# Reordering of the last four block steps across Pool, ScalarE, VectorE and TensorE, with the final GELU moved to other PSUM and SBUF space

A Trainium2 kernel in raw Bass, reviewed for correctness before it was run.

## The reference

~~~python
import numpy as np
import jax
import jax.numpy as jnp
def _softmax(x, axis=-1):
    return jax.nn.softmax(x, axis=axis)
def _gelu(x):
    return jax.nn.gelu(x, approximate=True)
def _silu(x):
    return jax.nn.silu(x)
def _sigmoid(x):
    return jax.nn.sigmoid(x)
def _layernorm(x, axis=-1, eps=1e-05):
    m = jnp.mean(x, axis=axis, keepdims=True)
    v = jnp.var(x, axis=axis, keepdims=True)
    return (x - m) / jnp.sqrt(v + eps)
def _scatter_add(tgt, idx, src, axis=0):
    return tgt.at[idx].add(src)
def _segment_sum(src, seg, n):
    return jax.ops.segment_sum(src, seg, n)
kernel_name = 'mk_recurrent_d1_jaxref_r8_4da4af'
def setup_inputs(seed: int=0):
    np.random.seed(seed)
    _w = jnp.asarray
    def _L0_attn_setup():
        import jax, jax.numpy as jnp
        import numpy as np
        B, S, D, L = (4, 256, 128, 4)
        def _retention(x, wkqv):
            d = x.shape[-1]
            k, q, v = jnp.split(x @ wkqv, 3, axis=-1)
            qkt = jnp.einsum('bid,bjd->bij', q, k) / jnp.sqrt(jnp.float32(d))
            s = x.shape[1]
            row_norm = 1.0 + jnp.sqrt(jnp.arange(s, dtype=x.dtype))[None, :, None]
            r = jnp.tril(qkt) / row_norm
            denom = jnp.clip(jnp.abs(r.sum(-1, keepdims=True)), 1.0, None)
            r = r / denom
            return jnp.einsum('bij,bjd->bid', r, v)
        def _groupnorm1(y, g, b, eps=1e-05):
            mu = y.mean(axis=(1, 2), keepdims=True)
            var = y.var(axis=(1, 2), keepdims=True)
            return (y - mu) / jnp.sqrt(var + eps) * g + b
        def _layernorm(y, g, b, eps=1e-05):
            mu = y.mean(-1, keepdims=True)
            var = y.var(-1, keepdims=True)
            return (y - mu) / jnp.sqrt(var + eps) * g + b
        key = jax.random.key(seed)
        ks = jax.random.split(key, 6)
        w = lambda k, shape: jax.random.normal(k, shape, jnp.float32) * 0.02
        return {'x': jax.random.normal(ks[0], (B, S, D), jnp.float32), 'Wkqv': w(ks[1], (L, D, 3 * D)), 'Wm1': w(ks[2], (L, D, 2 * D)), 'bm1': jnp.zeros((L, 2 * D), jnp.float32), 'Wm2': w(ks[3], (L, D, D)), 'bm2': jnp.zeros((L, D), jnp.float32), 'gn_g': jnp.ones((L, D), jnp.float32), 'gn_b': jnp.zeros((L, D), jnp.float32), 'Wf1': w(ks[4], (L, D, 2 * D)), 'bf1': jnp.zeros((L, 2 * D), jnp.float32), 'Wf2': w(ks[5], (L, 2 * D, D)), 'bf2': jnp.zeros((L, D), jnp.float32), 'ln_g': jnp.ones((L, D), jnp.float32), 'ln_b': jnp.zeros((L, D), jnp.float32)}
    _L0_attn_in = _L0_attn_setup()
    def _L0_ffn_setup():
        import jax, jax.numpy as jnp
        import numpy as np
        NUM_EXPERTS = 8
        N_EMBD = 128
        D_FF = 4 * N_EMBD
        B, S = (4, 256)
        key = jax.random.key(seed)
        ks = jax.random.split(key, 6)
        x = jax.random.normal(ks[0], (B, S, N_EMBD), dtype=jnp.float32)
        gate_w = jax.random.normal(ks[1], (N_EMBD, NUM_EXPERTS), dtype=jnp.float32) * 0.02
        w1 = jax.random.normal(ks[2], (NUM_EXPERTS, N_EMBD, D_FF), dtype=jnp.float32) * 0.02
        b1 = jnp.zeros((NUM_EXPERTS, D_FF), dtype=jnp.float32)
        w2 = jax.random.normal(ks[3], (NUM_EXPERTS, D_FF, N_EMBD), dtype=jnp.float32) * 0.02
        b2 = jnp.zeros((NUM_EXPERTS, N_EMBD), dtype=jnp.float32)
        return {'x': x, 'gate_w': gate_w, 'w1': w1, 'b1': b1, 'w2': w2, 'b2': b2}
    _L0_ffn_in = _L0_ffn_setup()
    _d = {'L0_attn_x': _L0_attn_in['x'], 'L0_attn_Wkqv': _L0_attn_in['Wkqv'], 'L0_attn_Wm1': _L0_attn_in['Wm1'], 'L0_attn_bm1': _L0_attn_in['bm1'], 'L0_attn_Wm2': _L0_attn_in['Wm2'], 'L0_attn_bm2': _L0_attn_in['bm2'], 'L0_attn_gn_g': _L0_attn_in['gn_g'], 'L0_attn_gn_b': _L0_attn_in['gn_b'], 'L0_attn_Wf1': _L0_attn_in['Wf1'], 'L0_attn_bf1': _L0_attn_in['bf1'], 'L0_attn_Wf2': _L0_attn_in['Wf2'], 'L0_attn_bf2': _L0_attn_in['bf2'], 'L0_attn_ln_g': _L0_attn_in['ln_g'], 'L0_attn_ln_b': _L0_attn_in['ln_b'], 'L0_ffn_gate_w': _L0_ffn_in['gate_w'], 'L0_ffn_w1': _L0_ffn_in['w1'], 'L0_ffn_b1': _L0_ffn_in['b1'], 'L0_ffn_w2': _L0_ffn_in['w2'], 'L0_ffn_b2': _L0_ffn_in['b2']}
    _x0 = _d['L0_attn_x']
    _d['L0_attn_x'] = jax.random.normal(jax.random.fold_in(jax.random.key(seed), 1), (8, 512, 128), dtype=_x0.dtype)
    del _x0
    return _d
def reference(L0_attn_x, L0_attn_Wkqv, L0_attn_Wm1, L0_attn_bm1, L0_attn_Wm2, L0_attn_bm2, L0_attn_gn_g, L0_attn_gn_b, L0_attn_Wf1, L0_attn_bf1, L0_attn_Wf2, L0_attn_bf2, L0_attn_ln_g, L0_attn_ln_b, L0_ffn_gate_w, L0_ffn_w1, L0_ffn_b1, L0_ffn_w2, L0_ffn_b2):
    def _L0_attn_ref(x, Wkqv, Wm1, bm1, Wm2, bm2, gn_g, gn_b, Wf1, bf1, Wf2, bf2, ln_g, ln_b):
        import jax, jax.numpy as jnp
        import numpy as np
        B, S, D, L = (4, 256, 128, 4)
        def _retention(x, wkqv):
            d = x.shape[-1]
            k, q, v = jnp.split(x @ wkqv, 3, axis=-1)
            qkt = jnp.einsum('bid,bjd->bij', q, k) / jnp.sqrt(jnp.float32(d))
            s = x.shape[1]
            row_norm = 1.0 + jnp.sqrt(jnp.arange(s, dtype=x.dtype))[None, :, None]
            r = jnp.tril(qkt) / row_norm
            denom = jnp.clip(jnp.abs(r.sum(-1, keepdims=True)), 1.0, None)
            r = r / denom
            return jnp.einsum('bij,bjd->bid', r, v)
        def _groupnorm1(y, g, b, eps=1e-05):
            mu = y.mean(axis=(1, 2), keepdims=True)
            var = y.var(axis=(1, 2), keepdims=True)
            return (y - mu) / jnp.sqrt(var + eps) * g + b
        def _layernorm(y, g, b, eps=1e-05):
            mu = y.mean(-1, keepdims=True)
            var = y.var(-1, keepdims=True)
            return (y - mu) / jnp.sqrt(var + eps) * g + b
        def block(h, p):
            wk, w1, b1, w2, b2, gg, gb, wf1, bf1_, wf2, bf2_, lg, lb = p
            r = _retention(h, wk)
            m = r @ w1 + b1
            a, gate = jnp.split(m, 2, axis=-1)
            m = a * jax.nn.silu(gate) @ w2 + b2
            m = _groupnorm1(m, gg, gb)
            y = m + h
            f = jax.nn.gelu(y @ wf1 + bf1_, approximate=False) @ wf2 + bf2_
            return (_layernorm(f + y, lg, lb), None)
        params = (Wkqv, Wm1, bm1, Wm2, bm2, gn_g, gn_b, Wf1, bf1, Wf2, bf2, ln_g, ln_b)
        out, _ = jax.lax.scan(block, x, params)
        return out
    def _L0_ffn_ref(x, gate_w, w1, b1, w2, b2):
        import jax, jax.numpy as jnp
        import numpy as np
        NUM_EXPERTS = 8
        N_EMBD = 128
        D_FF = 4 * N_EMBD
        B, S = (4, 256)
        Bb, Ss, D = x.shape
        x_flat = x.reshape(-1, D)
        router_logits = x_flat @ gate_w
        router_probs = jax.nn.softmax(router_logits, axis=-1)
        expert_idx = jnp.argmax(router_probs, axis=-1)
        expert_w = jnp.take_along_axis(router_probs, expert_idx[:, None], axis=1)[:, 0]
        out = jnp.zeros_like(x_flat)
        for e in range(NUM_EXPERTS):
            h = jax.nn.gelu(x_flat @ w1[e] + b1[e], approximate=False)
            y = h @ w2[e] + b2[e]
            sel = expert_idx == e
            out = out + jnp.where(sel, expert_w, 0.0)[:, None] * y
        return out.reshape(Bb, Ss, D)
    x = L0_attn_x
    xn = _layernorm(x, axis=-1)
    s = _L0_attn_ref(xn, L0_attn_Wkqv, L0_attn_Wm1, L0_attn_bm1, L0_attn_Wm2, L0_attn_bm2, L0_attn_gn_g, L0_attn_gn_b, L0_attn_Wf1, L0_attn_bf1, L0_attn_Wf2, L0_attn_bf2, L0_attn_ln_g, L0_attn_ln_b)
    g = _silu(_L0_ffn_ref(xn, L0_ffn_gate_w, L0_ffn_w1, L0_ffn_b1, L0_ffn_w2, L0_ffn_b2))
    x = x + s * g
    return x
_drawn_inputs = setup_inputs
def setup_inputs(seed=0):
    import zlib
    import numpy as np
    out = dict(_drawn_inputs(seed))
    spreads = {'L0_attn_bm1': (0.0, 0.8),
     'L0_attn_bm2': (0.0, 0.583),
     'L0_attn_gn_g': (1.0, 0.6),
     'L0_attn_gn_b': (0.0, 0.8),
     'L0_attn_bf1': (0.0, 0.8),
     'L0_attn_bf2': (0.0, 0.8),
     'L0_attn_ln_g': (1.0, 0.6),
     'L0_attn_ln_b': (0.0, 0.8),
     'L0_ffn_b1': (0.0, 0.8),
     'L0_ffn_b2': (0.0, 0.8)}
    factors = {'L0_attn_Wkqv': 8.0,
     'L0_attn_Wm1': 8.0,
     'L0_attn_Wm2': 8.0,
     'L0_attn_Wf1': 8.0,
     'L0_attn_Wf2': 8.0,
     'L0_ffn_gate_w': 5.782,
     'L0_ffn_w1': 8.0,
     'L0_ffn_w2': 8.0}
    for name, (base, spread) in spreads.items():
        noise = np.random.default_rng([zlib.crc32(name.encode()), seed]).standard_normal(out[name].shape)
        drawn = base * np.exp(spread * noise) if base else spread * noise
        out[name] = jnp.asarray(drawn.astype(out[name].dtype))
    for name, factor in factors.items():
        out[name] = (out[name] * factor).astype(out[name].dtype)
    return out
~~~

## The kernel before

This version passed the check below.

Parts that the change does not touch are left out, as marked.

~~~python
import concourse.bass as bass
from concourse import mybir
from contextlib import ExitStack
def retention_moe_kernel(nc, x, Wkqv, Wm1, bm1, Wm2, bm2, gn_g, gn_b, Wf1, bf1, Wf2, bf2, ln_g, ln_b,
                         gate_w, w1, b1, w2, b2, row_floor, out):
    f32 = mybir.dt.float32
    f32r = mybir.dt.float32r
    i32 = mybir.dt.int32
    u32 = mybir.dt.uint32
    ALU = mybir.AluOpType
    ACT = mybir.ActivationFunctionType
    AX = mybir.AxisListType.X
    B, S, D = x.shape
    L = Wkqv.shape[0]
    E, FF = w1.shape[0], w1.shape[2]
    P = 128
    C = S // P
    KF = FF // P
    NT = B * C
    TOK = B * S
    SLOT_TILES = (TOK + E * (P - 1)) // P
    H1 = D + 1
    ROW = D + 3
    EPS = 1e-5
    TILE_LAG = 2
    TILES = SLOT_TILES
    TURNS = TILES + TILE_LAG
    RING = 5
    assert D == P and KF == C and B == 2 * L and TILES == 39
    x_slots = nc.dram_tensor("x_slots", [TILES * P, ROW], f32, kind="Internal").ap()
    y_rows = nc.dram_tensor("y_rows", [TOK + TILES * P, D], f32, kind="Internal").ap()
    ctx = ExitStack()
    with ctx:
        def sb(name, shape, dt=f32):
            return ctx.enter_context(nc.sbuf_tensor(name, shape, dt))
        def sem(name):
            return ctx.enter_context(nc.semaphore(name))
        pair = ctx.enter_context(nc.psum_tensor("pair", [P, 2, 512], f32))
        bank = {k: ctx.enter_context(nc.psum_tensor(f"bank{k}", [P, 512], f32)) for k in range(2, 8)}
# ... lines 40 to 43 left out
        moe_w1 = sb("moe_w1", [P, E, FF + KF])
        moe_w2 = sb("moe_w2", [P, E, KF, D])
        moe_b2 = sb("moe_b2", [P, E, D])
        next_m = sb("next_m", [P, L, D])
        all_w = sb("all_w", [P, L, 2, 2 * D], f32r)
        all_w2 = sb("all_w2", [P, L, D])
        all_f1 = sb("all_f1", [P, L, 2 * D])
        f1_parts = sb("f1_parts", [P, L, 2, 2 * D], f32r)
        all_f2 = sb("all_f2", [P, L, 2, D])
        all_lg = sb("all_lg", [P, L, D])
        all_lb = sb("all_lb", [P, L, D])
        NPAR = 9
        WHOLE_FROM = 2.0 ** 23
# ... lines 57 to 77 left out
        y_sb = sb("y_sb", [P, 2, S])
        G_sb = sb("G_sb", [P, 2, S])
        zhat = sb("zhat", [P, 2, C, D])
        rs1 = sb("rs1", [P, C])
# ... lines 82 to 90 left out
        x_ve = sb("x_ve", [P, NT])
        x_rs = sb("x_rs", [P, NT])
        x_nb = sb("x_nb", [P, NT])
        gs_st = sb("gs_st", [P, 2, 6])
        gs_mv = sb("gs_mv", [P, 2])
        gs = sb("gs", [P, 2])
        gn_m = sb("gn_m", [P, 2])
        gn_nv = sb("gn_nv", [P, 1])
        gn_ve = sb("gn_ve", [P, 1])
        gn_rs = sb("gn_rs", [P, 1])
        gn_sc = sb("gn_sc", [P, 1])
        gn_d = sb("gn_d", [P, 1])
        gn_bi = sb("gn_bi", [P, 1])
        table_of = sb("table_of", [P, 4])
        eps_sb = sb("eps_sb", [P, 1])
        last_w = sb("last_w", [P, 2 * D])
        uT_sb = sb("uT_sb", [P, S])
        ln_sd = sb("ln_sd", [P, C])
        NROWS = 10 * L
        R_BM1, R_BM2, R_GG, R_GB, R_BF1, R_BF2, R_LG, R_LB = (L * k for k in (0, 2, 3, 4, 5, 7, 8, 9))
        rows = sb("rows", [NROWS, P])
        rowsT = sb("rowsT", [P, NROWS])
        scratch = moe_w2[:, :, :, :].rearrange("p e k d -> p (e k d)")
        wkqv_sb = scratch[:, 0:3 * L * D].rearrange("p (l f) -> p l f", l=L)
        w_whole = [wkqv_sb[:, l, 0:2 * D] for l in range(L - 1)] + [last_w[:, :]]
        wm1_sb = scratch[:, 3 * L * D:5 * L * D].rearrange("p (l f) -> p l f", l=L)
        wT_sb = [scratch[:, (5 * L + 3 * i) * D:(5 * L + 3 * i + 3) * D] for i in range(2)]
        fill = scratch[:, (5 * L + 6) * D:(5 * L + 6) * D + H1]
        b1_rows = sb("b1_rows", [E * KF, P])
        fill_info = sb("fill_info", [P, TILES, 2])
        TE = NT * E
        r_lg = sb("r_lg", [P, NT, E])
        r_a = sb("r_a", [P, NT, E])
        r_c = sb("r_c", [P, NT, E])
        r_oh = sb("r_oh", [P, NT, E])
        r_tot = sb("r_tot", [P, E, NT])
        r_cum = sb("r_cum", [P, E, NT])
# ... lines 128 to 181 left out
        gn_chain, gn_var, gn_rstd, gn_affine = sem("gn_chain"), sem("gn_var"), sem("gn_rstd"), sem("gn_affine")
        gn_done, y_done, G_done = sem("gn_done"), sem("y_done"), sem("G_done")
        z_half, part_made = sem("z_half"), sem("part_made")
        uT_split, y_high, y_split = sem("uT_split"), sem("y_high"), sem("y_split")
# ... lines 186 to 196 left out
        const_late, out_stored = sem("const_late"), sem("out_stored")
        gn_late, p_gl, p_nb = sem("gn_late"), sem("p_gl"), sem("p_nb")
        out_seeded, out_done = sem("out_seeded"), sem("out_done")
        block = ctx.enter_context(nc.Block())
# ... lines 201 to 211 left out
        LB = L * B
        LAG = 3
        PARTS = [("w", 0), ("f1", 0)] + [("w", l) for l in range(1, L)] + [("f1", l) for l in range(1, L)]
        def parts_made(what, l):
            return 2 * (PARTS.index((what, l)) + 1)
        EARLY, LATE = range(2)
        PLACES = [(s, place) for s in range(B, LB) for place in (EARLY, LATE) if (s, place) != (B, EARLY)][:TURNS]
# ... lines 219 to 242 left out
        def xT_bank(b):
            return pair[:, b % 2, :] if b < L else bank[2 + b % 2][:, :]
        def f1_bank(n, k):
            return bank[5 if n >= NO_TILES - 1 and k == 0 else 3 + k]
# ... lines 247 to 254 left out
        LAST_LAYER = LB - B
        NO_TILES = PLACES[-1][0] + 1
        ENDING = LB - 3
        assert NO_TILES <= ENDING
        LAST = LB - 1
        ENDING_B = ENDING % B
        SILU = (0, 1, 5, 2, 7, 6, 4, 3)
        SCALED = (0, 1, 2, 3)
        WEIGHED = (("scale", 5), ("scale", 6), ("scale", 7), ("bias", 7), ("bias", 6), ("bias", 5), ("x", 6), ("x", 7))
        AHEAD = B // 2
        HALF = S // 2
        @block.sync
        def _(sp):
# ... lines 268 to 277 left out
            for v, r in ((bm1.rearrange("l (k p) -> (l k) p", p=P), R_BM1), (bm2, R_BM2), (gn_g, R_GG),
                         (gn_b, R_GB), (bf1.rearrange("l (k p) -> (l k) p", p=P), R_BF1), (bf2, R_BF2),
                         (ln_g, R_LG), (ln_b, R_LB)):
                sp.dma_start(rows[r:r + v.shape[0], :], v).then_inc(rows_in, 16)
            sp.dma_start(all_f1[:, :, :], Wf1.rearrange("l p f -> p l f")).then_inc(f1_in, 16)
            sp.dma_start(floor_sb[:, :], row_floor).then_inc(floor_in, 16)
            sp.dma_start(b1_rows[:, :], b1.rearrange("e (k p) -> (e k) p", p=P)).then_inc(bias1_in, 16)
# ... lines 285 to 325 left out
            for b in range(B):
                sp.dma_start(y_tok[:, b, :].rearrange("p (c d) -> p c d", c=C),
                             y_rows[b * S:(b + 1) * S, :].rearrange("(c p) d -> p c d", p=P)).then_inc(y_in[b], 16)
            def store(b, tokens, finished):
                sp.wait_ge(dve_out, finished)
                sp.dma_start(out[b, tokens].rearrange("(c p) d -> p c d", p=P),
# ... lines 332 to 338 left out
        def _(pool):
# ... lines 340 to 389 left out
            SCATTERS = {2: (5, 1, 4), 3: (1, 1, 3), 4: (1, 1, 3), 5: (1, 1, 3), 6: (1, 2, 3), 7: (1, 0, 0)}
# ... lines 391 to 431 left out
            def scale(b):
# ... lines 433 to 435 left out
                pool.tensor_tensor(y, y, htok[:, b * C:(b + 1) * C, 0:D], ALU.mult).then_inc(e_mul, 1)
            def store(b):
                if b == 0:
                    pool.wait_ge(out_seeded, 16)
# ... lines 440 to 467 left out
            def ln_shifts(n):
# ... lines 469 to 472 left out
                pool.tensor_scalar(ln_nb[:, b, :], ln_nb[:, b, :], -1.0, None, ALU.mult).then_inc(ln_shift, 1)
            def gn_pow(n):
                pool.wait_ge(gn_var, n + 1)
                pool.tensor_tensor(gn_rs[:, :], gn_ve[:, :], half_neg[:, 0:1], ALU.pow).then_inc(gn_rstd, 1)
# ... lines 477 to 491 left out
            def step(l, t):
# ... lines 493 to 504 left out
                if s >= 1:
                    gn_pow(s - 1)
                if first and t == 1:
                    offsets()
# ... lines 509 to 524 left out
                pool.wait_ge(yt_weighed, i + 1)
                pool.indirect_dma_start(y_rows[:, :],
                                        bass.IndirectOffsetOnAxis(ap=slot_info[:, i, 0:1].bitcast(i32), axis=0),
                                        yt[ring(i)][:, :], None).then_inc(yt_out[ring(i)], 16)
            def ending():
                scale(0)
                gn_pow(28)
                store(0)
                ln_pow(27, 3)
                ln_shifts(27)
                scale(1)
                store(1)
                scale(2)
                rows_scale(27)
                gn_pow(29)
                rows_shift(27)
                weigh_scale()
                weigh_bias()
                ln_pow(28, 4)
                ln_shifts(28)
                scale(3)
                store(2)
                gn_pow(30)
                store(3)
                scale_ahead()
                shift_ahead()
                gn_pow(31)
                ln_pow(29, 5)
                store(4)
                store(5)
                ln_pow(30, 6)
            for s in range(NO_TILES + 1):
                step(s // B, s % B)
                if s == 0:
                    split_f1(0)
                    for l in range(1, L):
                        split_w(l)
                    choose_expert()
            ending()
        @block.scalar
        def _(act):
            act.dma_start(wkqv_sb, Wkqv.rearrange("l p f -> p l f")).then_inc(kqv_in, 16)
            act.dma_start(gate_sb[:, :], gate_w).then_inc(gate_in, 16)
            def normalised_inputs():
                for b in range(B + 1):
                    if b < B:
                        act.wait_ge(x_shift, b + 1)
                        for c in range(C - 1):
# ... lines 573 to 586 left out
            def tile_gelu(j):
                if j is not None and 1 <= j <= TILES:
# ... lines 589 to 591 left out
                    for k in range(KF):
                        last = act.activation(h_T[:, k * P:(k + 1) * P], bank[5][:, k * P:(k + 1) * P], ACT.Gelu,
                                              bias=w1_t[ring(i)][:, FF + k:FF + k + 1])
                    last.then_inc(h_done, 1)
# ... lines 596 to 624 left out
            def gate_silu(n):
                act.wait_ge(pe_g, n + 1)
                act.wait_ge(act_done, n)
                column = R_BM1 + 2 * (n // B) + 1
                act.activation(th_sb[:, :], bank[3][:, :], ACT.Silu, bias=rowsT[:, column:column + 1]).then_inc(th_done, 1)
            def gelu(l, t):
                if w := at(l, t, 2, B, LB):
                    n, b, li = w
                    if n == 0:
                        act.wait_ge(fb_done, 1)
                    if n == B:
                        act.wait_ge(fb_done, 2)
                    for i, k in enumerate(halves(l, t)):
                        act.wait_ge(pe_f1, n * 2 + i + 1)
                        act.activation(G_sb[:, k, :], f1_bank(n, k)[:, :], ACT.Gelu,
                                       bias=all_par[:, li, F_B + k:F_B + k + 1]).then_inc(G_done, 1)
            def last_gelu(half):
                part = slice(half * HALF, (half + 1) * HALF)
                act.wait_ge(pe_f1, 2 * LAST + half + 1)
                for k in range(2):
                    done = act.activation(G_sb[:, k, part], bank[5 - half][:, k * HALF:(k + 1) * HALF], ACT.Gelu,
                                          bias=all_par[:, L - 1, F_B + k:F_B + k + 1])
                done.then_inc(G_done, 1)
            def centre_shift(n):
                act.wait_ge(gn_chain, gn_steps(n, 1))
                act.activation(gn_d[:, :], gn_m[:, 0:1], ACT.Identity, bias=all_par[:, L - 1, W2_B:W2_B + 1], scale=-1.0)\
                    .then_inc(gn_late, 1)
            def affine(n):
                act.wait_ge(gn_rstd, n + 1)
                act.wait_ge(y_done, n)
                act.activation(gn_sc[:, :], gn_rs[:, :], ACT.Copy, scale=all_par[:, L - 1, GN_G:GN_G + 1]).then_inc(gn_late, 1)
                act.wait_ge(gn_late, 2 * (n - NO_TILES + 1))
                act.activation(gn_bi[:, :], gn_d[:, :], ACT.Identity, bias=all_par[:, L - 1, GN_B:GN_B + 1],
                               scale=gn_sc[:, :]).then_inc(gn_affine, 1)
            def shifted(n, part):
                act.wait_ge(gn_affine, n + 1)
                act.activation(y_sb[:, n % 2, part], hT[:, n % B, part], ACT.Identity, bias=gn_bi[:, :]).then_inc(gn_done, 1)
            def last_deviation(half):
                chunks = slice(half * C // 2, (half + 1) * C // 2)
# ... lines 664 to 673 left out
            def queries(l, t):
                if w := at(l, t, 0, B, LB):
                    act.wait_ge(pe_q, w[0] + 1)
                    act.activation(q_sb[:, :], pair[:, 0, :], ACT.Copy).then_inc(q_done, 1)
            def group_sums(n, li):
                act.wait_ge(pe_w2, n + 1)
# ... lines 680 to 690 left out
            def step(l, t):
# ... lines 692 to 711 left out
                tile_gelu(turn(l, t, EARLY))
                gelu(l, t)
                w = at(l, t, 3, B, LB)
                if w and w[0] < LAST_LAYER:
# ... lines 716 to 738 left out
            def ending():
                queries(*late(30, 0))
                residual(*late(28, 1))
                gate(*late(29, 1))
                table(ACT.Gelu, 0)
                gelu(*late(28, 2))
                table(ACT.Silu, 1)
                group_sums(29, L - 1)
                u_whole(30)
                queries(*late(31, 0))
                layernorm(*late(27, 3))
                silu(7)
                silu(6)
                gate_silu(30)
                centre_shift(29)
                affine(29)
                silu(4)
                shifted(29, slice(0, S))
                silu(3)
                u_whole(31)
                group_sums(30, L - 1)
                gate_silu(31)
                table(ACT.Gelu, 2)
                layernorm(*late(28, 3))
                gelu(*late(29, 2))
                centre_shift(30)
                affine(30)
                shifted(30, slice(0, S))
                gelu(*late(30, 2))
                centre_shift(31)
                affine(31)
                shifted(31, slice(0, HALF))
                shifted(31, slice(HALF, S))
                last_gelu(0)
                last_gelu(1)
                table(ACT.Sqrt, 3)
                last_deviation(0)
                last_deviation(1)
            normalised_inputs()
            steps(step, NO_TILES + 1)
            ending()
        @block.vector
        def _(dve):
            loaded = {}
            def ln_stats(k, chunks=range(C)):
                for c in chunks:
                    last = dve.bn_stats(ln_st[:, k % 2, c, :], z_bank(k, c // 2)[:, c * D:(c + 1) * D])
                last.then_inc(ln_chain, 1)
            def ln_moments(k):
                b = k % 2
                dve.wait_ge(ln_chain, 2 * k + 1)
                for c in range(C):
# ... lines 791 to 869 left out
            def later_biases():
# ... lines 871 to 873 left out
                dve.tensor_copy(moe_w1[:, :, FF:FF + KF], bank[5][:, 2 * L:2 * L + E * KF]
                                .rearrange("p (e k) -> p e k", k=KF)).then_inc(fb_done, 1)
            done = [0]
            def chain(inst):
                inst.then_inc(r_step, 1)
                done[0] += 1
                dve.wait_ge(r_step, done[0])
            def top_logit():
                dve.wait_ge(pe_gate, B)
# ... lines 883 to 919 left out
            def tokens(v, b):
                return v[:, b * C:(b + 1) * C, 0:D]
            def weigh(what, b):
                g, y = tokens(th_y, b), y_tok[:, b, :].rearrange("p (c d) -> p c d", c=C)
                k = WEIGHED.index((what, b))
# ... lines 925 to 961 left out
            def state_sums(n):
                dve.wait_ge(pe_S, n + 1)
                dve.tensor_copy(S_sb[:, 0, :], pair[:, 1, 0:H1]).then_inc(S_part, 1)
                for c in range(1, C - 1):
                    dve.wait_ge(S_part, n * (C - 2) + c)
# ... lines 967 to 1020 left out
            def last_sum_stats(half):
                dve.wait_ge(pe_w2, LAST + half + 1)
                last = dve.bn_stats(gs_st[:, half, :], pair[:, half, 0:HALF])
                if half:
                    last.then_inc(gs_chain, 1)
            def last_group_sums():
# ... lines 1027 to 1029 left out
                group_mean(LAST, k)
            def last_y(half):
                part = slice(half * HALF, (half + 1) * HALF)
                dve.wait_ge(gn_done, LAST + half + 1)
                dve.scalar_tensor_tensor(y_sb[:, LAST % 2, part], pair[:, half, 0:HALF], gn_sc[:, :],
                                         y_sb[:, LAST % 2, part], ALU.mult, ALU.add).then_inc(y_done, 1)
            def late_y(n):
                dve.wait_ge(gn_done, n + 1)
                dve.scalar_tensor_tensor(y_sb[:, n % 2, :], bank[6][:, :], gn_sc[:, :], y_sb[:, n % 2, :],
                                         ALU.mult, ALU.add).then_inc(y_done, 1)
            def split_u(l, t):
                if w := at(l, t, 0, B, LB):
                    dve.wait_ge(uT_done, w[0] + 1)
                    dve.tensor_tensor(uT_l[:, :], bank[2][:, :], uT_h[:, :], ALU.subtract).then_inc(uT_split, 1)
            def gn_moments(l, t):
                if w := at(l, t, 1, B, LB):
                    n, b, _ = w
# ... lines 1047 to 1054 left out
            def step(l, t):
# ... lines 1056 to 1092 left out
                if s == NO_TILES:
                    return
                for stage in ((gn_moments, z_stats, split_u) if first and 1 <= t < B - 1 else
                              (split_u, gn_moments, z_stats)):
                    stage(l, t)
                gn_shift(l, t)
# ... lines 1099 to 1111 left out
            def ending():
                gn_moments(*late(28, 1))
                split_u(*late(29, 0))
                gn_shift(*late(28, 1))
# ... lines 1116 to 1120 left out
                gate_tanh(29)
                gated(29)
                normalise_u(30)
                late_z_hat(27)
                weigh("scale", 5)
                gn_moments(*late(29, 1))
                state_sums(31)
                mask(31)
                weigh("scale", 6)
                weigh("scale", 7)
                gated(30)
                normalise_u(31)
                late_y(29)
                z_stats(*late(28, 2))
                z_moments(*late(28, 2))
                weigh("bias", 7)
                weigh("bias", 6)
                weigh("bias", 5)
                gated(31)
                late_z_hat(28)
                gn_moments(*late(30, 1))
                last_sum_stats(0)
                last_sum_stats(1)
                last_group_sums()
                late_y(30)
                z_stats(*late(29, 2))
                gn_moments(*late(31, 1))
                z_moments(*late(29, 2))
                centre(29)
                weigh("x", 6)
                finish(29, 1)
                last_y(0)
                last_y(1)
                z_stats(*late(30, 2))
                z_moments(*late(30, 2))
                weigh("x", 7)
                centre(30)
                last_stats(0)
                last_moments(0)
                finish(30, 2)
                last_stats(1)
                last_moments(1)
                last_rstd(0)
                centre(31, (0, 1))
                finish(31, 3, (0, 1))
                last_rstd(1)
                centre(31, (2, 3))
                finish(31, 4, (2, 3))
            def z_stats(l, t):
                if w := at(l, t, 2, B, LB):
                    dve.wait_ge(pe_z, w[0] + 1)
                    ln_stats(w[0])
            def z_moments(l, t):
                if w := at(l, t, 2, B, LB):
# ... lines 1175 to 1233 left out
        def _(pe):
            mm = nc.tensor.matmul
            pe.wait_ge(const_made, 7)
            def weights_T(l):
                need(pe, wT_done, l - 1)
                for j, part in enumerate((1, 0, 2)):
                    last = pe.transpose(bank[2 + l % 2][:, j * D:(j + 1) * D],
                                        wkqv_sb[:, l, part * D:(part + 1) * D], ident[:, :])
                last.then_inc(pe_wT, 1)
            def products(l):
                pe.wait_ge(wT_done, l + 1)
                need(pe, prod_done, l - 1)
                dst, src = bank[4 + l % 2], wT_sb[l % 2]
                mm(dst[:, 0:D], src[:, 0:D], src[:, D:2 * D], start=True, stop=True)
                mm(dst[:, D:3 * D], src[:, 2 * D:3 * D], wm1_sb[:, l, :], start=True, stop=True).then_inc(pe_prod, 1)
            def logits(b):
                pe.wait_ge(xT_done, b + 1)
# ... lines 1251 to 1254 left out
                last.then_inc(pe_gate, 1)
            def keep_warm(count, dst=bank[6]):
                for _ in range(count):
                    mm(dst[:, 0:2 * P], ident[:, :], ones[:, :], start=True, stop=True)
            def transposed_inputs():
                keep_warm(8)
                for b in range(B):
                    pe.wait_ge(xn_done, b + 1)
# ... lines 1263 to 1274 left out
                    if b == 0:
                        keep_warm(1)
                    if b == 1:
                        pe.wait_ge(gate_in, 16)
# ... lines 1279 to 1309 left out
            def tile_back(l, t, place):
# ... lines 1311 to 1316 left out
                for k in range(KF):
                    last = mm(bank[5][:, 0:D], h_T[:, k * P:(k + 1) * P],
                              moe_w2[:, bass.ds(e, 1), k, :].rearrange("p a d -> p (a d)"),
                              start=k == 0, stop=k == KF - 1)
                last.then_inc(pe_y, 1)
            def tile_front(l, t, place, gelu_read):
# ... lines 1323 to 1334 left out
                if j < TILES:
                    pe.wait_ge(xt_in[ring(j)], 16 * (rounds(j) + 1))
                    need(pe, xtT_done, j)
                    pe.wait_ge(G_done, gelu_read)
                    pe.transpose(bank[4][:, 0:P], xt[ring(j)][:, :], ident[:, :]).then_inc(pe_xt, 1)
            def bias_product(dst, layer):
                for k in range(2):
                    last = mm(dst[:, 2 * layer + k:2 * layer + k + 1], all_f1[:, layer, k * D:(k + 1) * D],
                              rowsT[:, R_BF2 + layer:R_BF2 + layer + 1], start=True, stop=True)
                return last
            def later_bias(t):
# ... lines 1346 to 1349 left out
                if t == 3 + L - 1:
                    pe.wait_ge(bias1_in, 16)
                    pe.transpose(bank[5][:, 2 * L:2 * L + E * KF], b1_rows[:, :], ident[0:E * KF, 0:E * KF])\
                        .then_inc(pe_fb, 1)
            def parts_product(dst, weights, cols, high, low, done):
                mm(dst[:, :], weights[:, 0, cols], high[:, :], start=True, stop=False)
                mm(dst[:, :], weights[:, 1, cols], high[:, :], start=False, stop=False)
                mm(dst[:, :], weights[:, 0, cols], low[:, :], start=False, stop=True).then_inc(done, 1)
            def gelu_first(l, t, i):
                if w := at(l, t, 2, B, LB):
# ... lines 1360 to 1365 left out
                    else:
                        pe.wait_ge(y_done, n + 1)
                    need(pe, G_done, 2 * n)
                    if k == 0 and n < NO_TILES - 1:
                        need(pe, gg_done, n + 2)
                    elif k == 0:
                        pe.wait_ge(yt_done, TILES)
                        need(pe, gn_chain, gn_steps(NO_TILES, 2) if n >= NO_TILES else 0)
                    else:
                        if l:
                            need(pe, xtT_done, turned(turns_before(l, t, LATE)))
                    cols = slice(k * D, (k + 1) * D)
                    if parted(l, t):
                        parts_product(f1_bank(n, k), f1_parts[:, li], cols, y_h, y_l, pe_f1)
                    else:
                        mm(f1_bank(n, k)[:, :], all_f1[:, li, cols], y_sb[:, n % 2, :], start=True, stop=True).then_inc(pe_f1, 1)
            def last_gelu_first(half):
                pe.wait_ge(y_done, LAST + half + 1)
                pe.wait_ge(G_done, 2 * LAST)
                for k in range(2):
                    last = mm(bank[5 - half][:, k * HALF:(k + 1) * HALF], all_f1[:, L - 1, k * D:(k + 1) * D],
                              y_sb[:, LAST % 2, half * HALF:(half + 1) * HALF], start=True, stop=True)
                last.then_inc(pe_f1, 1)
            def zhat_by_feature(l, t):
                w = at(l, t, 3, B, LB)
                if w and w[0] < LAST_LAYER:
                    n, b, _ = w
                    pe.wait_ge(z_done, n + 1)
                    for c in range(C):
                        last = pe.transpose(bank[7][:, c * P:(c + 1) * P], zhat[:, b % 2, c, :], ident[:, :])
                    last.then_inc(pe_zT, 1)
            def u_by_feature(l, t):
                if w := at(l, t, 0, B, LB):
                    n, b, _ = w
                    pe.wait_ge(u_done, n + 1)
                    need(pe, act_done, n)
                    for c in range(C):
                        last = pe.transpose(bank[2][:, c * P:(c + 1) * P], u_sb[:, c, :], ident[:, :])
                    last.then_inc(pe_uT, 1)
            def gelu_second(l, t):
                if w := at(l, t, 2, B, LB):
                    n = w[0]
                    need(pe, hT_done, min(n, LAST_LAYER))
                    if n == LAST - 1:
                        pe.wait_ge(act_done, LAST + 1)
                    elif n > LAST_LAYER:
                        pe.wait_ge(z_done, n)
                    if n == 0:
                        pe.wait_ge(fb_done, 1)
                        pe.wait_ge(f2_in, 16)
                    pe.wait_ge(G_done, 2 * n + 2)
                    z_chunks(n, range(C))
            def last_gelu_second(half):
                pe.wait_ge(G_done, 2 * LAST + half + 1)
                if half == 0:
                    pe.wait_ge(y_done, LAST)
                else:
                    pe.wait_ge(gn_chain, gn_steps(LAST, 2))
                z_chunks(LAST, (2 * half, 2 * half + 1))
            def z_chunks(n, chunks):
                for c in chunks:
                    at_c = slice(c * P, (c + 1) * P)
                    dst = z_bank(n, c // 2)[:, at_c]
                    mm(dst, y_sb[:, n % 2, at_c], ident[:, :], start=True, stop=False, is_transpose=True)
                    for k in range(2):
                        last = mm(dst, G_sb[:, k, at_c], all_f2[:, n // B, k, :], start=False, stop=k == 1)
                last.then_inc(pe_z, 1)
            def means(l, t):
                if w := at(l, t, 1, B, LB):
                    n, b, _ = w
                    pe.wait_ge(gs_done, n + 1)
                    if n < NO_TILES:
                        need(pe, G_done, 2 * n)
                        pe.wait_ge(gg_done, n + 1)
                    mean = mean_all if n >= NO_TILES - 1 else mean_of
                    mm(means_bank(n)[:, 0:2], mean[:, :], gs[:, :], start=True, stop=True).then_inc(pe_gn, 1)
            def late_means(n):
                pe.wait_ge(gs_done, n + 1)
                if n == NO_TILES:
                    pe.wait_ge(G_done, 2 * n)
                else:
                    pe.wait_ge(th_done, LAST + 1)
                    pe.wait_ge(gn_chain, gn_steps(n - 1, 2))
                mean = mean_of if n == LAST else mean_all
# ... lines 1450 to 1458 left out
            def states(n):
                for c in range(C - 1):
                    last = mm(pair[:, 1, c * H1:(c + 1) * H1], token_rows(n, c)[:, 0:D], token_rows(n, c), start=True, stop=True)
                last.then_inc(pe_S, 1)
            def query(n):
                mm(pair[:, 0, :], next_m[:, n // B, :], hT[:, n % B, :], start=True, stop=True).then_inc(pe_q, 1)
            def parts_gate(n):
                w = all_w[:, n // B]
# ... lines 1467 to 1469 left out
                need(pe, gn_chain, gn_steps(n - 1, 1) if n else 0)
                mm(bank[3][:, :], w[:, 0, D:2 * D], uT_h[:, :], start=True, stop=False)
                mm(bank[3][:, :], w[:, 1, D:2 * D], uT_h[:, :], start=False, stop=False)
                pe.wait_ge(uT_split, n + 1)
                mm(bank[3][:, :], w[:, 0, D:2 * D], uT_l[:, :], start=False, stop=True).then_inc(pe_g, 1)
            def parts_value(n):
                parts_product(bank[2], all_w[:, n // B], slice(0, D), uT_h, uT_l, pe_a)
# ... lines 1477 to 1487 left out
            def scores(n):
                pe.wait_ge(q_done, n + 1)
                for c in range(C):
                    at_c = slice(c * P, (c + 1) * P)
                    last = mm(pair[:, 0, at_c], hT[:, n % B, at_c], q_sb[:, at_c], start=True, stop=True)
                last.then_inc(pe_A, 1)
            def outputs(n):
                pe.wait_ge(A_done, n + 1)
                pe.wait_ge(S_done, n + 1)
                for c in range(C):
                    dst = pair[:, c // 2, (c % 2) * H1:(c % 2 + 1) * H1]
                    last = mm(dst, A_sb[:, c, :], token_rows(n, c), start=True, stop=c == 0)
                    if c:
                        last = mm(dst, q_sb[:, c * P:(c + 1) * P], S_sb[:, c - 1, :], start=False, stop=True)
                last.then_inc(pe_u, 1)
            def second_weight(n):
# ... lines 1504 to 1511 left out
            def last_second_weight(half):
                pe.wait_ge(act_done, LAST + 1)
                pe.wait_ge(u_done, LB)
                mm(pair[:, half, 0:HALF], all_w2[:, L - 1, :], gg_sb[:, half * HALF:(half + 1) * HALF],
                   start=True, stop=True).then_inc(pe_w2, 1)
            def step(l, t):
# ... lines 1518 to 1559 left out
                if first:
                    tile_front(l, t, EARLY, n2 * 2 + 2)
                for stage in ((gelu_second, u_by_feature) if first and t == 1 else
                              (gelu_second, means, u_by_feature) if first and 2 <= t < B - 1 else
                              (gelu_second, u_by_feature, means) if s >= NO_TILES else
                              (u_by_feature, gelu_second, means)):
                    stage(l, t)
                tile_front(l, t, LATE, n2 * 2 + 2)
                if l == 0 and t == B - 2:
                    pe.wait_ge(route_done, 1)
            def ending():
# ... lines 1571 to 1582 left out
                query(31)
                states(31)
                late_means(29)
                late_value(30)
                scores(31)
                late_gate(30)
                outputs(31)
                gelu_second(*late(28, 2))
                u_by_feature(*late(31, 0))
                second_weight(30)
                late_gate(31)
                late_value(31)
                gelu_first(*late(29, 2), 0)
                gelu_first(*late(29, 2), 1)
                late_means(30)
                last_second_weight(0)
                last_second_weight(1)
                keep_warm(1, bank[2])
                gelu_second(*late(29, 2))
                late_means(31)
                gelu_first(*late(30, 2), 0)
                gelu_first(*late(30, 2), 1)
                keep_warm(2, bank[2])
                gelu_second(*late(30, 2))
                last_gelu_first(0)
                last_gelu_first(1)
                last_gelu_second(0)
                last_gelu_second(1)
            transposed_inputs()
            steps(step, NO_TILES + 1)
            ending()
_INS = ['L0_attn_x', 'L0_attn_Wkqv', 'L0_attn_Wm1', 'L0_attn_bm1', 'L0_attn_Wm2', 'L0_attn_bm2', 'L0_attn_gn_g',
        'L0_attn_gn_b', 'L0_attn_Wf1', 'L0_attn_bf1', 'L0_attn_Wf2', 'L0_attn_bf2', 'L0_attn_ln_g', 'L0_attn_ln_b',
        'L0_ffn_gate_w', 'L0_ffn_w1', 'L0_ffn_b1', 'L0_ffn_w2', 'L0_ffn_b2']
def kernel(**inputs):
    import numpy as np
    import concourse.bacc as bacc
    from concourse import mybir as mb
    from concourse.bass_utils import run_bass_kernel_spmd
    nc = bacc.Bacc("TRN2", target_bir_lowering=False, num_devices=1)
    arrays, args = {}, []
    for name in _INS:
        a = np.ascontiguousarray(inputs[name])
        arrays[f"in_{name}"] = a
        args.append(nc.dram_tensor(f"in_{name}", a.shape, mb.dt.from_np(a.dtype), kind="ExternalInput").ap())
    B, S, D = inputs['L0_attn_x'].shape
    i = np.arange(S, dtype=np.float32).reshape(S // 128, 128).T
    arrays["row_floor"] = np.ascontiguousarray(np.sqrt(np.float32(D)) * (1 + np.sqrt(i))).astype(np.float32)
    args.append(nc.dram_tensor("row_floor", arrays["row_floor"].shape, mb.dt.float32, kind="ExternalInput").ap())
    out = nc.dram_tensor("out", (B, S, D), mb.dt.float32, kind="ExternalOutput").ap()
# ... lines 1633 to 1636 left out
~~~

## The change

The change shortens the tail of the kernel. The last batch's first FFN product moves to the two `pair` banks and its GELU output to a dead part of `moe_w2` (`G_last`), so TensorE can issue it without waiting for step 30's GELU to release banks 4 and 5. The group norm of step 31 is pulled forward on all four engines, with waits on `gn_late` guarding the shared group-norm scalars. Stores and weighing operations move into the idle gaps this opens.

~~~diff
--- before.py
+++ after.py
@@ -105,8 +105,9 @@
         eps_sb = sb("eps_sb", [P, 1])
         last_w = sb("last_w", [P, 2 * D])
         uT_sb = sb("uT_sb", [P, S])
         ln_sd = sb("ln_sd", [P, C])
+        G_last = moe_w2[:, 0:2, :, :].rearrange("p e k d -> p e (k d)")
         NROWS = 10 * L
         R_BM1, R_BM2, R_GG, R_GB, R_BF1, R_BF2, R_LG, R_LB = (L * k for k in (0, 2, 3, 4, 5, 7, 8, 9))
         rows = sb("rows", [NROWS, P])
         rowsT = sb("rowsT", [P, NROWS])
@@ -539,20 +540,21 @@
                 gn_pow(29)
                 rows_shift(27)
                 weigh_scale()
                 weigh_bias()
+                store(2)
                 ln_pow(28, 4)
                 ln_shifts(28)
                 scale(3)
-                store(2)
+                store(3)
                 gn_pow(30)
-                store(3)
+                pool.wait_ge(gn_late, 4)
+                gn_pow(31)
                 scale_ahead()
                 shift_ahead()
-                gn_pow(31)
                 ln_pow(29, 5)
+                store(5)
                 store(4)
-                store(5)
                 ln_pow(30, 6)
             for s in range(NO_TILES + 1):
                 step(s // B, s % B)
                 if s == 0:
@@ -641,9 +643,9 @@
             def last_gelu(half):
                 part = slice(half * HALF, (half + 1) * HALF)
                 act.wait_ge(pe_f1, 2 * LAST + half + 1)
                 for k in range(2):
-                    done = act.activation(G_sb[:, k, part], bank[5 - half][:, k * HALF:(k + 1) * HALF], ACT.Gelu,
+                    done = act.activation(G_last[:, k, part], pair[:, half, k * HALF:(k + 1) * HALF], ACT.Gelu,
                                           bias=all_par[:, L - 1, F_B + k:F_B + k + 1])
                 done.then_inc(G_done, 1)
             def centre_shift(n):
                 act.wait_ge(gn_chain, gn_steps(n, 1))
@@ -763,13 +765,13 @@
                 gelu(*late(29, 2))
                 centre_shift(30)
                 affine(30)
                 shifted(30, slice(0, S))
-                gelu(*late(30, 2))
                 centre_shift(31)
                 affine(31)
                 shifted(31, slice(0, HALF))
                 shifted(31, slice(HALF, S))
+                gelu(*late(30, 2))
                 last_gelu(0)
                 last_gelu(1)
                 table(ACT.Sqrt, 3)
                 last_deviation(0)
@@ -1135,26 +1137,27 @@
                 z_moments(*late(28, 2))
                 weigh("bias", 7)
                 weigh("bias", 6)
                 weigh("bias", 5)
+                weigh("x", 6)
                 gated(31)
                 late_z_hat(28)
                 gn_moments(*late(30, 1))
                 last_sum_stats(0)
                 last_sum_stats(1)
                 last_group_sums()
+                dve.wait_ge(gn_late, 3)
+                gn_moments(*late(31, 1))
                 late_y(30)
                 z_stats(*late(29, 2))
-                gn_moments(*late(31, 1))
+                last_y(0)
+                last_y(1)
                 z_moments(*late(29, 2))
                 centre(29)
-                weigh("x", 6)
                 finish(29, 1)
-                last_y(0)
-                last_y(1)
+                weigh("x", 7)
                 z_stats(*late(30, 2))
                 z_moments(*late(30, 2))
-                weigh("x", 7)
                 centre(30)
                 last_stats(0)
                 last_moments(0)
                 finish(30, 2)
@@ -1380,11 +1383,10 @@
                     else:
                         mm(f1_bank(n, k)[:, :], all_f1[:, li, cols], y_sb[:, n % 2, :], start=True, stop=True).then_inc(pe_f1, 1)
             def last_gelu_first(half):
                 pe.wait_ge(y_done, LAST + half + 1)
-                pe.wait_ge(G_done, 2 * LAST)
                 for k in range(2):
-                    last = mm(bank[5 - half][:, k * HALF:(k + 1) * HALF], all_f1[:, L - 1, k * D:(k + 1) * D],
+                    last = mm(pair[:, half, k * HALF:(k + 1) * HALF], all_f1[:, L - 1, k * D:(k + 1) * D],
                               y_sb[:, LAST % 2, half * HALF:(half + 1) * HALF], start=True, stop=True)
                 last.then_inc(pe_f1, 1)
             def zhat_by_feature(l, t):
                 w = at(l, t, 3, B, LB)
@@ -1422,14 +1424,15 @@
                 else:
                     pe.wait_ge(gn_chain, gn_steps(LAST, 2))
                 z_chunks(LAST, (2 * half, 2 * half + 1))
             def z_chunks(n, chunks):
+                g = G_last if n == LAST else G_sb
                 for c in chunks:
                     at_c = slice(c * P, (c + 1) * P)
                     dst = z_bank(n, c // 2)[:, at_c]
                     mm(dst, y_sb[:, n % 2, at_c], ident[:, :], start=True, stop=False, is_transpose=True)
                     for k in range(2):
-                        last = mm(dst, G_sb[:, k, at_c], all_f2[:, n // B, k, :], start=False, stop=k == 1)
+                        last = mm(dst, g[:, k, at_c], all_f2[:, n // B, k, :], start=False, stop=k == 1)
                 last.then_inc(pe_z, 1)
             def means(l, t):
                 if w := at(l, t, 1, B, LB):
                     n, b, _ = w
@@ -1597,16 +1600,15 @@
                 late_means(30)
                 last_second_weight(0)
                 last_second_weight(1)
                 keep_warm(1, bank[2])
+                late_means(31)
                 gelu_second(*late(29, 2))
-                late_means(31)
                 gelu_first(*late(30, 2), 0)
                 gelu_first(*late(30, 2), 1)
-                keep_warm(2, bank[2])
-                gelu_second(*late(30, 2))
                 last_gelu_first(0)
                 last_gelu_first(1)
+                gelu_second(*late(30, 2))
                 last_gelu_second(0)
                 last_gelu_second(1)
             transposed_inputs()
             steps(step, NO_TILES + 1)
~~~

## The check

The check is the build for the chip, then a run in the instruction-level simulator with its race detector on. The run must end, and the outputs must be finite and agree with the reference within bounds. The ways it can end:

A. it passes
B. a data race: two accesses to the same memory (SBUF, PSUM or DRAM) that nothing orders, a PSUM bank conflict among them
C. a semaphore race: a wait that different increments can meet, or an increment or clear that is not ordered with a wait and can change what the wait sees
D. deadlock or hang: instructions wait on each other for ever, whether the build finds the cycle, the simulator stops, or the run times out
E. NaN or inf turns up in an output or on the way
F. wrong values: finite, but they differ from the reference by more than the check allows
G. a read of memory that was never written or still holds another tile's data, or an access out of bounds
H. the build refuses the kernel: no space, an operand or instruction that the hardware rules do not allow, or a check of the builder such as low-precision accumulation
I. the chip stops the program with an error

## The review, before the run

Constants: B=8, L=4, LB=32, LAST=31, LAST_LAYER=24, and 41 turns give NO_TILES=29.

**`y_sb` (least trust).** It has two slots chosen by `n % 2`, so steps 29 and 31 share slot 1.
- The late reader of step 29 is `gelu_second(29)`. Its `z_chunks` does `mm(dst, y_sb[:, n % 2, at_c], ident[:, :], ... is_transpose=True)` over all four chunks.
- The next writer is ScalarE's `shifted(31, ...)`, which waits only for `gn_affine` 32.
- Before the change, two things ordered them. ScalarE ran `gelu(30)` first, which needs `pe_f1` 62, and TensorE issues `gelu_first(30)` after `gelu_second(29)`. In addition, `late_means(31)` came after `gelu_second(29)`.
- Both orderings are gone: `gelu(30)` now follows `shifted(31)`, and `late_means(31)` now precedes `gelu_second(29)`.
- What remains before `shifted(31)` is `gn_late`; `gn_rstd` 32 from `gn_pow(31)`, `gn_var` 32 and `pe_gn` 32; and `y_done` 31 from `late_y(30)`. VectorE's `z_stats(29)`, which waits for `pe_z` 30, comes after `late_y(30)`. It protects `last_y` but not ScalarE's write.
- In the other direction, `gelu_second(29)` waits for `G_done` 60 and `z_done` 29, both earlier than `shifted(31)`. Nothing orders the pair.
- The window is real. After `late_means(31)`, TensorE starts twelve fp32 matmuls while a few small VectorE, Pool and ScalarE operations plus `late_y(30)` lead to the overwrite. Late chunks can read step 31's shift.

**`gn_ve`.** This is one `[P, 1]` buffer. `gn_pow(30)` reads it on Pool, and `gn_moments(31)` must rewrite it before signalling `gn_var` 32. Previously `late_y(30)` stood between them through `gn_done`, `affine(30)` and `gn_rstd` 31. The new `dve.wait_ge(gn_late, 3)` proves only that `centre_shift(30)` has read `gn_m`. Unless the omitted body of `gn_moments` waits for `gn_rstd`, this is a second unordered pair.

**`gn_m`, `gn_rs`, `gn_sc`.** `gn_late` reaches 1 to 6 in ScalarE order. The value 3 follows the read of `gn_m` for step 30, and 4 follows the read of `gn_rs`. `affine(31)` waits for `y_done` 31 before replacing `gn_sc`. Safe.

**`pair` banks.** `last_gelu_first(half)` waits for `y_done` 32 or 33, which `last_y(half)` raises after its read of that same bank. The two halves use different banks, so the bank-collision rule on the Trainium skill's PSUM page is met. `last_gelu` waits for `pe_f1` 63 or 64. Safe.

**Banks 3, 4 and 5.** `late_means(31)` still waits for `th_done` 32 and `gn_steps(30, 2)`. `gelu_first(30)` still waits for `G_done` 60. Dropping the `G_done` 62 wait is right, since banks 4 and 5 are no longer reused. Safe.

**`G_last`.** The shape is [P, 2, 512]. The last expert product precedes `yt_done` TILES, which TensorE awaits before the late `gelu_first`. The MoE reads of `moe_w2` are therefore finished. An omitted late alias is possible, but none is visible.

**`G_sb`.** `gelu(30)` still follows `gelu_second(29)` through `pe_f1`. Safe.

**Counts.** `pe_f1` reaches 62 at step 30, then 63 and 64. `G_done` is 62, then 63 and 64. `pe_z` is 31, then 32 and 33. `gn_done` is 32 and 33. Each matches its waits. `weigh` still follows the `WEIGHED` order.

**Deadlock.** Pool blocks on `gn_late` 4, which needs `gn_pow(30)` (already issued) and `late_y(29)`. `gn_pow(31)` needs `late_means(31)`, now earlier on TensorE. `store(5)` needs `finish(29, 1)`, whose `ln_pow(29, 5)` comes first. No cycle found.

**Numerics and build.** The arithmetic, dtypes and operand shapes are unchanged. If the overwrite went unreported, the result would be finite wrong values for batch 5.

Chances: A 8%, B 83%, C 1%, D 2%, E 1%, F 3%, G 1%, H 1%, I 0%.

Forecast: B

## The result

The version failed with a data race.

~~~text
RaceCondition: Single-core race (core 0)
WRITE(gn_ve) without proper synchronization with prior op READ(gn_ve) which is Pool instruction #297, but this WRITE is only synchronized with Pool instructions through #294.
Prior Instruction I-1544 :  PL TensorTensor wait:S[gn_var]>=31 out=[dt.float32@gn_rs_set:[[1, 128], [1, 1]]] in=[dt.float32@gn_ve_set:[[1, 128], [1, 1]], dt.float32@half_neg_set:[[4, 128], [1, 1]]] op=AluOpType.pow  update:S[gn_rstd]++1
Current Instruction I-5513 : DVE TensorScalarPtr wait:S[gn_chain]>=122 out=[dt.float32@gn_ve_set:[[1, 128], [1, 1]]] in=[dt.float32@gn_nv_set:[[1, 128], [1, 1]], -1, 0.00001] op0=AluOpType.mult reverse0=False op1=AluOpType.add reverse1=False apply_transpose=False is_tensor_scalar_addr=False is_scalar_tensor_tensor=False is_tensor_tensor_scan=False negate_second_output=False  update:S[gn_var]++1
~~~

## The repair

A later version passed the same check. Against the failing version:

~~~diff
--- before.py
+++ after.py
@@ -762,18 +762,19 @@
                 gate_silu(31)
                 table(ACT.Gelu, 2)
                 layernorm(*late(28, 3))
                 gelu(*late(29, 2))
                 centre_shift(30)
                 affine(30)
                 shifted(30, slice(0, S))
                 centre_shift(31)
                 affine(31)
+                act.wait_ge(pe_z, 30)
                 shifted(31, slice(0, HALF))
                 shifted(31, slice(HALF, S))
                 gelu(*late(30, 2))
                 last_gelu(0)
                 last_gelu(1)
                 table(ACT.Sqrt, 3)
                 last_deviation(0)
                 last_deviation(1)
             normalised_inputs()
@@ -1139,19 +1140,19 @@
                 weigh("bias", 6)
                 weigh("bias", 5)
                 weigh("x", 6)
                 gated(31)
                 late_z_hat(28)
                 gn_moments(*late(30, 1))
                 last_sum_stats(0)
                 last_sum_stats(1)
                 last_group_sums()
-                dve.wait_ge(gn_late, 3)
+                dve.wait_ge(gn_late, 4)
                 gn_moments(*late(31, 1))
                 late_y(30)
                 z_stats(*late(29, 2))
                 last_y(0)
                 last_y(1)
                 z_moments(*late(29, 2))
                 centre(29)
                 finish(29, 1)
                 weigh("x", 7)
~~~

## Which parts matter

Each of these was run through the same check:

- only the part of the repair at lines 771 to 771 (from `shifted(31, slice(0, HALF))`) of the failing version: failed with a data race, as before
- only the part of the repair at lines 1148 to 1148 (from `dve.wait_ge(gn_late, 3)`) of the failing version: failed with a data race ("RaceCondition: Single-core race (core 0) / WRITE(y_sb) without proper synchronization with prior op READ(y_sb) which is PE instruction #1899, but this WRITE is only synchronized with PE instructions through #1898. / Prior Instruction I-9888 :  PE Matmult wait:S[G_done]>=60 out=[dt.float32@bank7_set:[[512, 128], [1, 128]]] in=[dt.float32@ident_set:[[128, 128], [1, 128]], dt.float32@y_sb_set+512:[[1024, 128], [1, 128]]] start_tensor_calc=True stop_tensor_calc=False is_transpose=True tile_size=(128, 128) tile_position=(0, 0) ")

## Why

The fault is two unordered pairs created by pulling step 31's group norm forward. The tool reports one at a time, and the part runs show both.

**The reported pair, `gn_ve`.** `gn_ve` is a single `[P, 1]` buffer.
- The prior access is a Pool pow that reads it after `S[gn_var]>=31`. `gn_pow(n)` waits for `n + 1`, so this is `gn_pow(30)`.
- The current access is a VectorE write of `gn_ve` that updates `gn_var`. In VectorE order it belongs to `gn_moments(*late(31, 1))`.

Before the change, `late_y(30)` came first on VectorE. It waits for `gn_done` 31, which `shifted(30, ...)` raises after `gn_affine` 31. That follows `affine(30)`, which waits for `gn_rstd` 31, and `gn_rstd` 31 is raised by `gn_pow(30)`. That chain put the Pool read before the VectorE write.

The change put `gn_moments(31)` ahead of `late_y(30)`, guarded by `dve.wait_ge(gn_late, 3)`. On ScalarE the `gn_late` increments run as follows: 1 from `centre_shift(29)`, 2 from `affine(29)`, 3 from `centre_shift(30)`, 4 from `affine(30)`. Of these four, only the fourth comes behind a wait for `gn_rstd` 31. The third proves that `gn_m` was read and says nothing about `gn_pow(30)`'s read of `gn_ve`. Hence the message that the write is synchronized with Pool only through #294 while the read is #297.

**The second pair, `y_sb`.** With only the `gn_late` repair, the tool reports a write of `y_sb` against PE #1899, a transpose matmul that waits for `G_done>=60` and reads `y_sb_set+512`. `2 * n + 2` = 60 gives n = 29. An offset of 512 in rows of 1024 is slot 1, chunk 0. So the reader is the first chunk of `gelu_second(29)`. The writer's line is not printed. Steps 29 and 31 share slot 1, and the repair's other line stands just before `shifted(31, ...)`, so that is the writer.

Three things ordered this pair before the change, and each was undone:
- `gelu(*late(30, 2))` on ScalarE preceded `shifted(31, ...)`. It needs `pe_f1` from `gelu_first(30)`, which TensorE issues after `gelu_second(29)`.
- `late_means(31)` followed `gelu_second(29)` on TensorE.
- `z_stats(29)`, which waits for `pe_z` 30, preceded `gn_moments(31)` on VectorE.

The printed bound of #1898, one short of the reader, fits `late_means(31)` now standing directly before `gelu_second(29)`. Its body is partly left out, so this is an inference.

**The repair.** `dve.wait_ge(gn_late, 4)` makes the `gn_ve` write wait for `affine(30)`, and so for `gn_pow(30)`. `act.wait_ge(pe_z, 30)` makes the overwrite of slot 1 wait for the last matmul of step 29, since `z_chunks` raises `pe_z` once per step up to there. Both are waits on the completion of the earlier accesses, so they cure the races and do not merely silence the check. Each alone still failed with a data race, so both are needed.

The repair leaves the `pair` banks, `G_last`, the dropped `G_done` wait and the moved stores and `weigh` calls as they were, and that version passed. None of them had to be changed.

The evidence does not settle what Pool #294 is, nor how the run's values would have looked without the detector (not run).

## On a chip

Yes, depending on timing: `gn_pow(30)` could read step 31's variance (batch 6), and late chunks of `gelu_second(29)` could read step 31's data in `y_sb` (batch 5), giving finite wrong values. This rests on the code and on the Trainium skill's page "Trainium Architecture — The Big Picture", which says that engines run in parallel and order only through semaphores. No chip run is shown.

## The review in hindsight

The review was right, and it found both pairs. For `y_sb` the deciding step was to list what had ordered `gelu_second(29)` before `shifted(31)` and to find that each had been moved away. For `gn_ve` it was the remark that `dve.wait_ge(gn_late, 3)` "proves only that `centre_shift(30)` has read `gn_m`". That is the pair the tool reported first, and the repair's 4 answers it directly.

One small flaw: "Before the change, two things ordered them" misses a third. `z_stats(29)`, with its wait for `pe_z` 30, stood before `gn_moments(31)` on VectorE. The conclusion does not change.

The review gave `y_sb` the least trust and made the `gn_ve` race conditional on an omitted body, while the tool stopped on `gn_ve` first. The part runs confirm that both were real.

## What to carry to other kernels

When an operation moves earlier in one engine's stream, list every buffer it overwrites and find the wait that used to follow each old reader; the order may have come only from neighbours that were moved past. A wait count on a shared semaphore proves at most the accesses that are complete when that increment is made, so walk the increments in order and name what each one proves, buffer by buffer. With buffers indexed by `n % 2`, check step n against every engine's readers of step n - 2. One reported race may hide another, so fix each pair and run again.
